# A change to a kernel

A Trainium2 kernel in raw Bass. Each change is traced through the code before it is run; then its result is given, and at the end why.

## The inputs

From the reference program:

~~~python
kernel_name = 'mk_vit_tower_cls_d2_tok_img1024_r4_85823e'
~~~

The reference program's inputs, by name, type and shape:

~~~text
x: float32 [8, 256, 64, 2]
cls_tok: float32 [1, 1, 256]
L0_tok_log_dt: float32 [256]
L0_tok_inv_A_real: float32 [256, 64]
L0_tok_A_imag: float32 [256, 64]
L0_tok_B_ri: float32 [256, 64, 2]
L0_attn_W_qkv: float32 [256, 768]
L0_attn_b_qkv: float32 [768]
L0_attn_W_proj: float32 [256, 256]
L0_attn_b_proj: float32 [256]
L0_ffn_Wr: float32 [256, 8]
L0_ffn_W1: float32 [8, 256, 384]
L0_ffn_W2: float32 [8, 384, 256]
L0_ffn_W3: float32 [8, 256, 384]
L1_attn_in_proj_w: float32 [768, 256]
L1_attn_in_proj_b: float32 [768]
L1_attn_out_proj_w: float32 [256, 256]
L1_attn_out_proj_b: float32 [256]
L1_attn_Qp_w: float32 [64, 256]
L1_attn_Qp_b: float32 [64]
L1_attn_Kp_w: float32 [64, 256]
L1_attn_Kp_b: float32 [64]
L1_attn_Vp_w: float32 [256, 256]
L1_attn_Vp_b: float32 [256]
L1_attn_lam: float32 []
L1_attn_ff1_w: float32 [1024, 256]
L1_attn_ff1_b: float32 [1024]
L1_attn_ff2_w: float32 [256, 1024]
L1_attn_ff2_b: float32 [256]
L1_attn_ln1_g: float32 [256]
L1_attn_ln1_b: float32 [256]
L1_attn_ln2_g: float32 [256]
L1_attn_ln2_b: float32 [256]
L1_ffn_w_gate: float32 [704, 256]
L1_ffn_w_up: float32 [704, 256]
L1_ffn_w_down: float32 [256, 704]
~~~

## The kernel

This version passes the check below. Parts that the changes do not touch are left out, as marked.

~~~python
import math
from contextlib import ExitStack
import concourse.bass as bass
from concourse import mybir
ALU = mybir.AluOpType
ACT = mybir.ActivationFunctionType
AX = mybir.AxisListType
F32 = mybir.dt.float32
I32 = mybir.dt.int32
ds = bass.ds
P = 128
BATCH = 8
HID = 256
SEQ = 256
NST = 64
TOK = HID + 1
KC = SEQ // P
TILES = BATCH * 2 + 1
CLS = TILES - 1
LN_EPS = 1e-5
class Steps:
    def __init__(self, eng, sem, per_unit=0):
        self.eng, self.sem, self.per = eng, sem, per_unit
        self.base, self.before, self.n = 0, 0, 0
    def begin(self):
        self.before, self.n = self.base + self.n, 0
    def unit(self, u):
        self.base, self.n = self.before + u * self.per, 0
# ... lines 29 to 31 left out
        self.base, self.n = self.before + units * self.per, 0
# ... lines 33 to 36 left out
    def wait(self):
        self.eng.wait_ge(self.sem, self.base + self.n)
# ... lines 39 to 49 left out
def bc(ap, axis, count):
    ap = ap.unsqueeze(axis)
    shape = list(ap.shape)
    shape[axis] = count
    return ap.broadcast_to(shape)
# ... lines 55 to 58 left out
    ts, stt = nc.vector.tensor_scalar, nc.vector.scalar_tensor_tensor
# ... lines 60 to 77 left out
def tokenizer(nc, mem, io, loads, sem, sb, pb):
    NB = 32
    NA = SEQ // NB
    HB = 16
# ... lines 82 to 85 left out
    h, ident = mem["h"], mem["ident"]
# ... lines 87 to 89 left out
    E = sb("tk_e", [P, 3, 2, P])
# ... lines 91 to 100 left out
    QB = sb("tk_qb", [P, 2, 2, HB, NB])
    KT = sb("tk_k", [P, NB, P])
    ps = pb("tk_ps", [P, 8, 512])
# ... lines 104 to 112 left out
    def grid(t, j):
        return t[:, 0:t.shape[1] // j * j].rearrange("p (h j) -> p h j", j=j)
# ... lines 115 to 118 left out
    with nc.Block() as block:
        @block.sync
        def _(sp):
# ... lines 122 to 128 left out
            sp.dma_start(ident[:, :], ident_in).then_inc(x_in, 16)
            sp.wait_ge(pst, 1)
            sp.dma_start(h[0:BATCH, CLS, :], cls_tok[0, 0, :].partition_broadcast(BATCH)).then_inc(cls_in, 16)
            for dst, src in loads:
                sp.dma_start(dst, src).then_inc(fetched, 16)
            sp.wait_ge(pst, 2)
            sp.dma_start(x_rows.rearrange("(t p) l -> p t l", p=P), bc(zero[:, :], 1, NT)).then_inc(emptied, 16)
# ... lines 136 to 139 left out
        def _(act):
            cp = nc.scalar.activation
            act.wait_ge(g_im, 1)
            cp(GP[:, 1], G[:, 1], ACT.Copy).then_inc(g_ps, 1)
            act.wait_ge(g_re, 1)
            cp(G[:, 0], GP[:, 0], ACT.Copy).then_inc(g_sb, 1)
            act.wait_ge(g_sb, 1)
            def first_step(k, p):
                cp(U[:, p].rearrange("p r h (c a) -> p r h c a", c=BATCH)[:, :, :, :, 0],
                   G[:, :, :, ds(k * HB, HB)].rearrange("p q c h -> p q h c"), ACT.Copy).then_inc(u_act, 1)
            def block_powers(k, p):
                cp(QB[:, p, :, :, :], Q[:, :, ds(k * HB, HB), :], ACT.Copy).then_inc(q_block, 1)
            def take(k, p):
                act.wait_ge(k_ps, k + 1)
                cp(KT[:, :, ds(k * HB, HB)].rearrange("p b h -> p h b"),
                   ps[:, p, :].rearrange("p (h b) -> p h b", b=NB), ACT.Copy).then_inc(k_sb, 1)
# ... lines 156 to 175 left out
        def _(pool):
# ... lines 177 to 181 left out
            nc.gpsimd.memset(mem["eye8"][:, :, :], 0.0).then_inc(eye, 1)
# ... lines 183 to 256 left out
        def _(dve):
# ... lines 258 to 283 left out
            def grow(m, j, lo, n, parts):
# ... lines 285 to 287 left out
                for q in parts:
                    a, b = grid(TR[:, q, 0:n * j], j), grid(TP[:, 0:n * j], j)
# ... lines 290 to 315 left out
            s(tt(tr[0], C[:, 0], bc(BP[:, 0], 1, BATCH), ALU.mult))
            s(tt(tr[1], C[:, 1], bc(BP[:, 1], 1, BATCH), ALU.mult))
# ... lines 318 to 330 left out
            def block_re(k, p, first):
# ... lines 332 to 334 left out
                for q, n, op in ((0, HB, ALU.add), (1, HV, ALU.subtract)):
# ... lines 336 to 338 left out
                    s(tt(a, bc(g[:, q], 3, NA - 1), bc(pa[:, 0], 2, BATCH), ALU.mult))
                    s(tt(b, bc(g[:, 1 - q], 3, NA - 1), bc(pa[:, 1], 2, BATCH), ALU.mult))
# ... lines 341 to 347 left out
            with dve.Fori(1, BLOCKS // 2) as i:
# ... lines 349 to 359 left out
        def _(pe):
            def products(k, p, first):
# ... lines 362 to 368 left out
                for i in range(HB):
                    for r in range(2):
                        for q in range(2):
                            rows = slice(q * NST, (q + 1) * NST)
                            last = nc.tensor.matmul(ps[rows, p, i * NB:(i + 1) * NB], U[rows, p, r, i, :],
                                                    QB[rows, p, r, i, :], start=(r == 0), stop=(r == 1))
# ... lines 375 to 377 left out
            with pe.Fori(1, BLOCKS // 2) as i:
# ... lines 379 to 382 left out
            for g in range(8):
                for j in range(4):
                    last = nc.tensor.transpose(ps[:, g, j * P:(j + 1) * P], KT[:, 4 * g + j, :], ident[:, :])
                last.then_inc(t_ps, 1)
def aggregate(nc, mem, tiles=range(TILES)):
    for t in tiles:
        nc.vector.bn_aggr(mem["mv"][:, t, :], mem["bn"][:, t, :])
def reciprocal_deviation(nc, pool, mem, s, ranges=(slice(0, TILES),)):
    mv, rstd, mhalf = mem["mv"], mem["rstd"], mem["mhalf"]
    for r in ranges:
        s(nc.gpsimd.tensor_scalar(rstd[:, r], mv[:, r, 1], LN_EPS, None, ALU.add))
        s(nc.gpsimd.memset(mhalf[:, r], -0.5))
    s.wait()
# ... lines 396 to 401 stand in the diff
        src, m, r = h[:, t, :], mv[:, t, 0:1], rstd[:, t:t + 1]
    else:
        src, m, r = h[:, ds(t, 1), :], mv[:, ds(t, 1), 0], rstd[:, ds(t, 1)]
    return nc.vector.tensor_scalar(out, src, m, r, ALU.subtract, ALU.mult)
def logit(c):
    return math.log(c / (1 - c))
def band_steps(nc, s, S, T):
    ts = nc.vector.tensor_scalar
# ... lines 410 to 423 left out
def banded_attention(nc, mem, w, loads, sem, sb, pb):
    h, ident = mem["h"], mem["ident"]
# ... lines 426 to 429 left out
    xT = sb("ba_xT", [P, 2, KC, TOK])
# ... lines 431 to 435 left out
    S = sb("ba_s", [P, 2, 2, TOK])
    T = sb("ba_t", [P, 4, 2, TOK])
    E = sb("ba_e", [P, 2, 2, TOK])
# ... lines 439 to 448 left out
    ps = pb("ba_ps", [P, 8, 512])
    XB, QB, KB, VB, CB, YB = 0, 1, 3, 5, 6, 7
    names = ("xn_ready", "x_ps", "xt_ready", "xc_ready", "q_ps", "k_ps", "qk_sb", "v_ps", "v_sb", "s_ps",
             "s_sb", "max_ready", "e_ready", "pt_ps", "pt_sb", "o_ps", "on_ready", "ot_ps", "ot_sb", "y_ps", "y_free",
             "h_done", "hb_ready", "vst", "pst", "xct_ps", "xct_sb", "fetched",
# ... lines 454 to 457 left out
    with nc.Block() as block:
        @block.sync
        def _(sp):
            for dst, src in loads:
                sp.dma_start(dst, src).then_inc(z["fetched"], 16)
            sp.wait_ge(z["fetched"], 16 * len(loads))
        @block.gpsimd
        def _(pool):
            clear_spent(pool, mem)
            s = Steps(pool, z["pst"])
# ... lines 468 to 471 left out
            def front(u, p):
                if not isinstance(u, int):
                    pool.wait_ge(z["k_ps"], u - 1)
                nc.gpsimd.tensor_copy(xT[:, p, :, 0:1], xTc[:, :, ds(u, 1)]).then_inc(z["xc_ready"], 1)
            def with_bias(u, p):
                if not isinstance(u, int):
                    pool.wait_ge(z["h_done"], u - 1)
                nc.gpsimd.tensor_tensor(hb[:, p], h[:, ds(2 * u, 2), :], bc(w["bp"][:, :], 1, 2), ALU.add
# ... lines 480 to 487 left out
            with pool.Fori(1, BATCH // 2) as i:
# ... lines 489 to 492 left out
            s(nc.gpsimd.tensor_tensor(qm[:, :, :, :], bc(qc[:, :, :], 3, BATCH),
                                      bc(mem["eye8"][:, :, :], 1, KC), ALU.mult))
# ... lines 495 to 497 left out
        def _(act):
            act.wait_ge(z["xct_ps"], 1)
            nc.scalar.activation(xTc[:, :, :], ps[:, YB, 0:KC * BATCH].rearrange("p (k b) -> p k b", k=KC),
                                 ACT.Copy).then_inc(z["xct_sb"], 1)
            def queries(u, p):
                act.wait_ge(z["x_ps"], u + 1)
                nc.scalar.activation(xT[:, p, :, 1:TOK], ps[:, XB, :].rearrange("p (k t) -> p k t", k=KC),
                                     ACT.Copy).then_inc(z["xt_ready"], 1)
                act.wait_ge(z["q_ps"], u + 1)
                for m in range(KC):
                    nc.scalar.activation(qT[:, p, m, :], ps[:, QB + m, 0:TOK], ACT.Identity,
                                         bias=w["bqk"][:, m:m + 1]).then_inc(z["qk_sb"], 1)
                    nc.scalar.activation(qc[:, m, ds(u, 1)], ps[:, QB + m, 0:1], ACT.Identity,
                                         bias=w["bqk"][:, m:m + 1])
            def keys(u):
                act.wait_ge(z["k_ps"], u + 1)
                for m in range(KC):
                    nc.scalar.activation(kT[:, ds(u, 1), m, :], ps[:, KB + m, 0:TOK], ACT.Identity,
                                         bias=w["bqk"][:, KC + m:KC + m + 1]).then_inc(z["qk_sb"], 1)
# ... lines 517 to 520 left out
            def turned_out(u):
                act.wait_ge(z["ot_ps"], u + 1)
                nc.scalar.activation(oT[:, :, :], ps[:, KB + 1, :].rearrange("p (m q) -> p m q", m=KC),
                                     ACT.Copy).then_inc(z["ot_sb"], 1)
            def body(u, p, first, more):
                act.wait_ge(z["s_ps"], u + 1)
                nc.scalar.activation(S[:, p], ps[:, QB:QB + 2, 0:TOK], ACT.Copy, scale=SCALE
                                     ).then_inc(z["s_sb"], 1)
                if not first:
                    probs(u - 1)
                if more:
                    queries(u + 1, 1 - p)
                if not first:
                    turned_out(u - 1)
                act.wait_ge(z["max_ready"], u + 1)
                for t in range(2):
                    nc.scalar.activation(E[:, p, t, :], S[:, p, t, :], ACT.Exp, bias=nm[:, p, t:t + 1],
                                         accum_out=sums[:, p, t:t + 1]).then_inc(z["e_ready"], 1)
                if more:
                    keys(u + 1)
# ... lines 541 to 552 left out
            nc.scalar.activation(ptc[:, 0:2, :], ps[:, KB, 0:2 * BATCH].rearrange("p (c b) -> p c b", c=2),
                                 ACT.Copy).then_inc(z["ptc_sb"], 1)
# ... lines 555 to 557 left out
            nc.scalar.activation(oTc[:, :, :], ps[:, VB, 0:KC * BATCH].rearrange("p (m b) -> p m b", m=KC),
                                 ACT.Copy).then_inc(z["oc_sb"], 1)
        @block.vector
        def _(dve):
            s = Steps(dve, z["vst"], 16)
# ... lines 563 to 573 left out
            normalise(nc, mem, CLS, xnc[:, :]).then_inc(z["xn_ready"], 1)
            def front(u):
                if not isinstance(u, int) or u:
                    dve.wait_ge(z["x_ps"], u)
                normalise(nc, mem, 2 * u, xn[:, 0, :])
                normalise(nc, mem, 2 * u + 1, xn[:, 1, :]).then_inc(z["xn_ready"], 1)
# ... lines 580 to 608 left out
            def body(u, p, first, more):
                s.base, s.n = s.before + (0 if first else (BAND + FINISH) * u - FINISH), 0
                if more:
                    front(u + 1)
                dve.wait_ge(z["s_sb"], u + 1)
                band_steps(nc, s, S[:, p], [T[:, j] for j in range(4)])
                if not first:
                    output(u - 1, 1 - p)
                banded_scores(nc, s, S[:, p], [T[:, j] for j in range(4)])
                nc.vector.tensor_reduce(nm[:, p, :], S[:, p], AX.X, ALU.max, negate=True
                                        ).then_inc(z["max_ready"], 1)
                if more:
                    values(u + 1)
                if not first:
                    add(u - 1, 1 - p)
                assert s.n == BAND + (0 if first else FINISH)
# ... lines 625 to 655 left out
        def _(pe):
            pe.wait_ge(z["xn_ready"], 1)
# ... lines 658 to 661 left out
            def turn(u):
                pe.wait_ge(z["xn_ready"], u + 2)
                for k in range(KC):
                    for t in range(2):
                        last = nc.tensor.transpose(ps[:, XB, k * 2 * P + t * P:k * 2 * P + (t + 1) * P],
                                                   xn[:, t, k * P:(k + 1) * P], ident[:, :])
                last.then_inc(z["x_ps"], 1)
# ... lines 669 to 768 left out
            for m in range(KC):
                for b in range(BATCH):
                    dst = ps[:, VB, m * BATCH + b:m * BATCH + b + 1]
# ... lines 772 to 788 left out
        last = nc.tensor.matmul(out, lhs[a], rhs[b], start=start and i == 0,
                                stop=stop and i == 2)
    return last
NE, HD = 8, 384
# ... lines 793 to 795 left out
def routed_experts(nc, mem, w, d, loads, sem, sb, pb):
    h, ident = mem["h"], mem["ident"]
# ... lines 798 to 803 left out
    top = sb("ex_top", [P, TILES, 8])
# ... lines 805 to 810 left out
    before = sb("ex_before", [P, P])
# ... lines 812 to 815 left out
    base = sb("ex_base", [P, NE])
# ... lines 817 to 826 left out
    xT = sb("ex_xT", [P, 2, KC, P])
    sl = sb("ex_sl", [P, 2, HD])
    hid = sb("ex_hid", [P, 2, HD])
# ... lines 830 to 834 left out
    ps = pb("ex_ps", [P, 8, 512])
    LB, RB = 2, 3
    XB, GB, UB, TB, YB = 0, 2, 4, 6, 7
# ... lines 838 to 847 left out
    with nc.Block() as block:
        @block.sync
        def _(sp):
            for dst, src in loads:
                sp.dma_start(dst, src).then_inc(z["fetched"], 16)
# ... lines 853 to 866 left out
        def _(pool):
            clear_spent(pool, mem)
            s = Steps(pool, z["pst"])
            reciprocal_deviation(nc, pool, mem, s)
            pool.sem_inc(z["norm_ready"], 1)
# ... lines 872 to 878 left out
            s(g.affine_select(out=valid[:, CLS:TILES], in_=valid[:, CLS:TILES], compare_op=ALU.is_ge, fill=0.0,
                              base=BATCH - 1, pattern=[[0, 1]], channel_multiplier=-1))
# ... lines 881 to 899 left out
        def _(act):
            cp = nc.scalar.activation
            for u in range(BATCH + 1):
                act.wait_ge(z["x_ps"], u + 1)
# ... lines 904 to 906 left out
                cp(xs[:, u % 2, :, 0:cols], ps[:, XB + u % 2, :].rearrange("p (k t) -> p k t", k=KC)[:, :, 0:cols],
                   ACT.Copy).then_inc(z["xs_ready"], 1)
            act.wait_ge(z["d_ready"], 1)
            cp(wt[:, :, :], wt[:, :, :], ACT.Exp).then_inc(z["ex_ready"], 1)
            def turned(t):
# ... lines 912 to 916 left out
            def result(t):
# ... lines 918 to 920 left out
                cp(y[:, t % 3, :], ps[:, YB, 0:SEQ], ACT.Copy).then_inc(z["y_ready"], 1)
            turned(0)
            for t in range(NT):
# ... lines 924 to 926 left out
                cp(sl[:, t % 2, :], ps[:, GB + t % 2, 0:HD], ACT.Silu).then_inc(z["sl_ready"], 1)
# ... lines 928 to 933 left out
        def _(dve):
            tt, ts, stt = nc.vector.tensor_tensor, nc.vector.tensor_scalar, nc.vector.scalar_tensor_tensor
            s = Steps(dve, z["vst"])
            s(nc.vector.memset(lg[:, :, NE:NE + 6], LOW))
            s(nc.vector.memset(rep[:, :, 2:8], LOW))
            dve.wait_ge(z["norm_ready"], 1)
            for u in range(BATCH):
                normalise(nc, mem, 2 * u, xn[:, 2 * u, :])
                normalise(nc, mem, 2 * u + 1, xn[:, 2 * u + 1, :]).then_inc(z["xn_ready"], 1)
            normalise(nc, mem, CLS, xn[:, CLS, :]).then_inc(z["xn_ready"], 1)
# ... lines 944 to 1008 left out
            def hidden(t):
                dve.wait_ge(z["u_ps"], t + 1)
                dve.wait_ge(z["sl_ready"], t + 1)
                if t >= 2:
                    dve.wait_ge(z["ht_ps"], t - 1)
                tt(hid[:, t % 2, :], sl[:, t % 2, :], ps[:, UB + t % 2, 0:HD], ALU.mult).then_inc(z["hid_ready"], 1)
            def turned(t):
# ... lines 1016 to 1037 left out
        def _(pe):
            mm = nc.tensor.matmul
            def turn(u):
                pe.wait_ge(z["xn_ready"], u + 1)
                if u >= 2:
                    pe.wait_ge(z["xs_ready"], u - 1)
                rows, tiles = (BATCH, 1) if u == BATCH else (P, 2)
                for t in range(tiles):
                    for k in range(KC):
                        last = nc.tensor.transpose(ps[:, XB + u % 2, k * 2 * P + t * P:k * 2 * P + t * P + rows],
                                                   xn[0:rows, 2 * u + t, k * P:(k + 1) * P],
                                                   ident[0:rows, 0:rows])
                last.then_inc(z["x_ps"], 1)
# ... lines 1051 to 1079 left out
            def up(t, m, e):
                bank, done = ((GB, "g_ps"), (UB, "u_ps"))[m]
# ... lines 1082 to 1118 left out
def fused_attention(nc, mem, w, loads, sem, sb, pb):
    ident, zt = mem["ident"], mem["z"]
    NH, DH, R, KEEP, FILL = 16, 16, 64, 51, 5
# ... lines 1122 to 1129 left out
    xT = sb("fa_xT", [P, KC, TOK])
# ... lines 1131 to 1149 left out
    E = sb("fa_e", [P, 2, 2, TOK])
# ... lines 1151 to 1153 left out
    top = sb("fa_top", [P, 8])
# ... lines 1155 to 1166 left out
    hm = sb("fa_hm", [P, NC4, NH])
# ... lines 1168 to 1177 left out
    ps = pb("fa_ps", [P, 8, 512])
    SB, PB, CB, FB = 0, 4, 6, 7
# ... lines 1180 to 1205 left out
    with nc.Block() as block:
        @block.sync
        def _(sp):
            for dst, src in loads:
                sp.dma_start(dst, src).then_inc(z["fetched"], 16)
            sp.wait_ge(z["fetched"], 16 * len(loads))
        @block.gpsimd
        def _(pool):
            clear_spent(pool, mem)
            s = Steps(pool, z["pst"])
# ... lines 1216 to 1220 left out
            pool.sem_inc(z["norm_ready"], 1)
# ... lines 1222 to 1237 left out
            def base(u):
                pool.wait_ge(z["xn_ready"], u + 2)
                g.tensor_tensor(zt[:, ds(2 * u, 2), :], xn[:, :, :], bc(sbo[:, :], 1, 2), ALU.add
                                ).then_inc(z["zb_ready"], 1)
            def class_column(u):
                pool.sem_inc(z["pool_go"], 1)
                g.tensor_copy(xT[:, :, 0:1], xTc[:, :, ds(u, 1)]).then_inc(z["xc_ready"], 1)
# ... lines 1245 to 1263 left out
            def body(u, p, first, more):
                for sl in range(SLOTS):
                    if sl == 1 and more:
                        base(u + 1)
                        pool.wait_ge(z["f_free"], f_before(u, 1, first, more))
                        class_column(u + 1)
                    if sl == 5 and not first:
                        sparse_sum(u - 1, 1 - p)
                    if more and FRONT.get(sl - 1, "")[:1] == "k":
                        low_keys(u + 1, 1 - p, int(FRONT[sl - 1][1]))
                    if sl:
                        pool.wait_ge(z["e_ready"], u * SLOTS + sl + 1)
                        if sl == 1 and not first:
                            pool.wait_ge(z["ctx_done"], u)
                        pool.sem_inc(z["pool_go"], 1)
                        g.tensor_copy(e0[:, p, :, sl - 1], E[:, (p + sl) % 2, :, 0]).then_inc(z["e0_done"], 1)
                class_part(u, p)
# ... lines 1281 to 1298 left out
            step(g.tensor_tensor(q2m[:, :, :], bc(q2c[:, :], 2, BATCH), mem["eye8"][0:R, :, :], ALU.mult))
# ... lines 1300 to 1309 left out
        def _(act):
            cp = nc.scalar.activation
            act.wait_ge(z["norm_ready"], 1)
            cp(sg[:, 1:2], w["lam"][:, :], ACT.Exp, scale=-1.0).then_inc(z["ast"], 1)
# ... lines 1314 to 1344 left out
            def convert_keys(u, p, c):
                act.wait_ge(z["km_ready"], 4 * u + c + 1)
                cp(khl[0][:, p, c, 0:TOK], km[:, c % 2, :], ACT.Copy).then_inc(z["kh_done"], 1)
# ... lines 1348 to 1355 left out
            def body(u, p, first, more):
                for sl in range(SLOTS):
# ... lines 1358 to 1377 left out
                    for t in range(2):
                        dst = E2[:, t, 0:TOK] if sl == 0 else E[:, par, t, :]
# ... lines 1380 to 1401 left out
            cp(pt2c[0:1, 2, :], ps[0:1, PB + 1, 2 * BATCH:3 * BATCH], ACT.Copy).then_inc(z["ptc_sb"], 1)
# ... lines 1403 to 1405 left out
            cp(ptc[0:1, 2, :], ps[0:1, PB, 2 * P:3 * P], ACT.Copy).then_inc(z["ptc_sb"], 1)
        @block.vector
        def _(dve):
            tt, ts, stt = nc.vector.tensor_tensor, nc.vector.tensor_scalar, nc.vector.scalar_tensor_tensor
            s = Steps(dve, z["vst"], 0)
# ... lines 1411 to 1422 left out
            dve.wait_ge(z["norm_ready"], 1)
            normalise(nc, mem, CLS, xnc[:, :]).then_inc(z["xn_ready"], 1)
            def front(u):
# ... lines 1426 to 1430 left out
                normalise(nc, mem, 2 * u + 1, xn[:, 1, :]).then_inc(z["xn_ready"], 1)
            def values(u, t, before):
                dve.wait_ge(z["f_ps"], before + 1)
                dst = v[:, ds(u, 1), t, :] if t < 2 else vc[:, ds(u, 1), :]
                tt(dst, ps[:, FB, :], w["bv"][:, :], ALU.add).then_inc(z["f_free"], 1)
# ... lines 1436 to 1619 left out
        def _(pe):
            mm = nc.tensor.matmul
            pe.wait_ge(z["xn_ready"], 1)
# ... lines 1623 to 1626 left out
            def front_step(u, name, before):
                if not isinstance(before, int) or before:
                    pe.wait_ge(z["f_free"], before)
                if name == "x":
                    pe.wait_ge(z["xn_ready"], u + 2)
# ... lines 1632 to 1653 left out
            def scores(u, sl, p, first):
# ... lines 1655 to 1663 left out
                for t in range(2):
# ... lines 1665 to 1668 left out
                    else:
                        c, j = divmod(sl - 1, 4)
                        rows = slice(32 * j, 32 * j + 2 * DH)
# ... lines 1672 to 1698 left out
            def weighted(u, sl, p, before=None):
# ... lines 1700 to 1707 left out
                for t in range(2):
                    for c in range(2):
                        cols = slice(SEQ, 2 * SEQ) if sl == 2 else slice(hd * DH, (hd + 1) * DH)
                        rhs = v[:, img, c, cols] if isinstance(img, int) else v[:, ds(img, 1), c, cols]
                        dst = (ps[:, FB, t * SEQ:(t + 1) * SEQ] if sl == 2 else
# ... lines 1713 to 1733 left out
            def body(u, p, first, more):
                for sl in range(SLOTS):
                    b = f_before(u, sl, first, more)
                    scores(u, sl, p, first)
                    if more and sl in FRONT and sl not in LATE:
                        front_step(u + 1, FRONT[sl], b)
                    if not first or sl >= 2:
                        turn_probs(u, sl, p)
                    if not first or sl >= 3:
                        weighted(u, sl, p, b)
                    if more and sl in LATE:
                        front_step(u + 1, FRONT[sl], b)
                    if not first and sl == 4:
                        turn_context(u - 1, b)
                    if not first and sl == 6:
                        project(b)
# ... lines 1750 to 1771 left out
            for n_done, (j, rows, src, bank, name, probs, width, out) in enumerate((
# ... lines 1773 to 1781 left out
                for m in range(KC):
                    feats = slice(j * SEQ + m * P, j * SEQ + (m + 1) * P)
                    for b in range(BATCH):
                        dst = ps[:, out, (m * BATCH + b) * width:(m * BATCH + b + 1) * width]
# ... lines 1786 to 1796 left out
def feed_forward(nc, mem, w, weights, own, loads, sem, sb, pb):
    h, zt, ident, mv, bn = mem["h"], mem["z"], mem["ident"], mem["mv"], mem["bn"]
    FF = 1024
    NF = FF // P
    x = sb("ff_x", [P, 2, SEQ])
    xT = sb("ff_xT", [P, 2, KC, P])
    hid = sb("ff_hid", [P, 2, NF, P])
# ... lines 1804 to 1814 left out
    ps = pb("ff_ps", [P, 8, 512])
    XB, HB, YB = 0, 2, 6
# ... lines 1817 to 1827 left out
    with nc.Block() as block:
        @block.sync
        def _(sp):
            for name, (dst, src) in zip(("f1_in", "f2_in"), weights):
                sp.dma_start(dst, src).then_inc(z[name], 16)
            for dst, src in own:
                sp.dma_start(dst, src).then_inc(z["own_in"], 16)
            for dst, src in loads:
                sp.dma_start(dst, src).then_inc(z["fetched"], 16)
# ... lines 1837 to 1839 left out
        def _(pool):
            clear_spent(pool, mem)
            s = Steps(pool, z["pst"])
            reciprocal_deviation(nc, pool, mem, s)
            pool.sem_inc(z["norm_ready"], 1)
# ... lines 1845 to 1876 left out
        def _(act):
            def turned(u, p):
                act.wait_ge(z["x_ps"], u + 1)
                nc.scalar.activation(xT[:, p], ps[:, XB + p, 0:2 * P].rearrange("p (k t) -> p k t", k=KC), ACT.Copy
                                     ).then_inc(z["xt_ready"], 1)
            def hidden(u, p):
                act.wait_ge(z["hid_ps"], u + 1)
                for f in range(NF):
                    nc.scalar.activation(hid[:, p, f, :], ps[:, HB + 2 * p + f // 4, (f % 4) * P:(f % 4 + 1) * P],
                                         ACT.Relu, bias=w["c1"][:, f:f + 1]).then_inc(z["hid_ready"], 1)
            def body(u, p, first, more):
                if more:
                    hidden(u + 1, 1 - p)
                if not isinstance(u, int) or u + 2 < TILES:
                    turned(u + 2, p)
# ... lines 1892 to 1896 left out
        def _(dve):
            s = Steps(dve, z["vst"])
            tt, ts = nc.vector.tensor_tensor, nc.vector.tensor_scalar
            def rows(u, p):
                s(ts(x[:, p, :], tile_of(zt, u), *((mv[:, u, 0:1], mem["rstd"][:, u:u + 1]) if isinstance(u, int)
                     else (mv[:, ds(u, 1), 0], mem["rstd"][:, ds(u, 1)])), ALU.subtract, ALU.mult))
                s.wait()
                s(tt(x[:, p, :], x[:, p, :], w["g1"][:, :], ALU.mult))
                s.wait()
                s(tt(x[:, p, :], x[:, p, :], w["b1"][:, :], ALU.add))
                s.wait()
                dve.sem_inc(z["x_ready"], 1)
# ... lines 1909 to 1931 left out
            def body(u, p, first, more):
                s.base = s.before + (0 if first else u * 10 - 4 - (3 if isinstance(u, int) and u == TILES - 1 else 0))
                if not first:
                    s.base += SCALED * parts_before(u)
                s.n = 0
                if not isinstance(u, int) or u + 2 < TILES:
                    dve.wait_ge(z["xb_ready"], u + 1)
                    dve.wait_ge(z["x_ps"], u + 1)
                    rows(u + 2, p)
                if has_part(u):
                    dve.wait_ge(z["fetched"], 16 * len(loads))
                    if not first:
                        dve.wait_ge(z["w_rounded"], u)
                    scaled(nc, s, part(u), wt[:, :, :], wm[:, :, :], wsc[:, :], wiv[:, :])
                    dve.sem_inc(z["w_scaled"], 1)
                sums(u, p)
                if not first:
                    finish(u - 1, 1 - p)
            dve.wait_ge(z["norm_ready"], 1)
            dve.wait_ge(z["own_in"], 16 * len(own))
            rows(0, 0)
            rows(1, 1)
            s.begin()
            pipelined(dve, TILES, body)
            s.base, s.n = s.before + 10 * TILES - 4 - 2 * 3 + SCALED * PARTS, 0
# ... lines 1957 to 1960 left out
        def _(pe):
            mm = nc.tensor.matmul
            def turn(u, p):
                pe.wait_ge(z["x_ready"], u + 1)
                if not isinstance(u, int) or u >= 2:
                    pe.wait_ge(z["xt_ready"], u - 1)
                for k in range(KC):
                    last = nc.tensor.transpose(ps[:, XB + p, k * P:(k + 1) * P], x[:, p, k * P:(k + 1) * P],
                                               ident[:, :])
                last.then_inc(z["x_ps"], 1)
            def hidden(u, p):
                pe.wait_ge(z["xt_ready"], u + 1)
                if not isinstance(u, int) or u >= 2:
                    pe.wait_ge(z["hid_ready"], (u - 1) * NF)
                for f in range(NF):
                    for k in range(KC):
                        last = mm(ps[:, HB + 2 * p + f // 4, (f % 4) * P:(f % 4 + 1) * P],
                                  w["f1"][:, k, f * P:(f + 1) * P], xT[:, p, k, :], start=(k == 0),
                                  stop=(k == KC - 1))
                last.then_inc(z["hid_ps"], 1)
            def body(u, p, first, more):
                if more:
                    hidden(u + 1, 1 - p)
                if not isinstance(u, int) or u + 2 < TILES:
                    turn(u + 2, p)
                pe.wait_ge(z["hid_ready"], (u + 1) * NF)
                if not isinstance(u, int) or u >= 2:
                    pe.wait_ge(z["y_read"], u - 1)
                for f in range(NF):
                    last = mm(ps[:, YB + p, 0:SEQ], hid[:, p, f, :], w["f2"][:, f, :], start=(f == 0),
                              stop=(f == NF - 1))
                last.then_inc(z["y_ps"], 1)
            turn(0, 0)
            turn(1, 1)
            pe.wait_ge(z["f1_in"], 16)
            hidden(0, 0)
            pe.wait_ge(z["f2_in"], 16)
            pipelined(pe, TILES, body)
BLK = 16
EXPO = 0x7F800000
SPREAD = 1.5 * 2.0 ** 22
def scaled(nc, s, src, t, m, sc, iv):
    ts, tt = nc.vector.tensor_scalar, nc.vector.tensor_tensor
    s(nc.vector.tensor_reduce(sc, src, AX.X, ALU.max, apply_absolute_value=True))
    s.wait()
    s(ts(sc, sc, 1.0 / 6.0, 1e-12, ALU.mult, ALU.max))
    s.wait()
    s(nc.vector.reciprocal(iv, sc))
    s.wait()
    s(ts(iv, iv, 1.0 - 2.0 ** -24, None, ALU.mult))
    s.wait()
    s(tt(t, src, bc(iv, 2, BLK), ALU.mult))
    s.wait()
    s(ts(m.bitcast(I32), t.bitcast(I32), EXPO, None, ALU.bitwise_and))
    s.wait()
    s(ts(m, m, 1.0, SPREAD, ALU.max, ALU.mult))
    s.wait()
def rounded(eng, s, q, t, m, sc):
    s(eng.tensor_tensor(t, t, m, ALU.add))
    s.wait()
    s(eng.tensor_tensor(t, t, m, ALU.subtract))
    s.wait()
    s(eng.tensor_tensor(q, t, bc(sc, 2, BLK), ALU.mult))
    s.wait()
SCALED, ROUNDED = 7, 3
def quantised_ffn(nc, mem, w, out, sem, sb, pb):
    h, ident = mem["h"], mem["ident"]
    HI = 704
    NH6 = -(-HI // P)
    HALF = HI // 2
    NBX, NBH = SEQ // BLK, HI // BLK
# ... lines 2032 to 2043 stand in the diff
    ht = sb("qf_ht", [P, 2, HI])
# ... lines 2045 to 2069 stand in the diff
        bank = ps[:, j % 8, :]
        if j < 6:
            g, a = divmod(j, 3)
            n = min(2 * P, HI - 2 * P * a)
            return [(wg[:, g, :, 2 * P * a:2 * P * a + n], bank.rearrange("p (k n) -> p k n", k=KC)[:, :, 0:n])]
        a = j - 6
        src = bank.rearrange("p (c r) -> p c r", c=2)
        if a < 2:
            return [(wd[:, 2 * a:2 * a + 2, :], src)]
        return [(wd[:, 4, :], src[:, 0, :]), (wd[0:64, 5, :], src[0:64, 1, :])]
    with nc.Block() as block:
        @block.sync
        def _(sp):
            with sp.Fori(0, BATCH) as b:
                sp.wait_ge(z["h_done"], 2 * b + 2)
                sp.dma_start(out[ds(b, 1), 1:TOK, :].rearrange("b (c p) l -> p (b c) l", p=P),
                             h[:, ds(2 * b, 2), :]).then_inc(z["stored"], 16)
            sp.wait_ge(z["h_done"], TILES)
            sp.dma_start(out[:, 0, :], h[0:BATCH, CLS, :]).then_inc(z["stored"], 16)
            sp.wait_ge(z["stored"], 16 * (BATCH + 1))
        @block.gpsimd
        def _(pool):
# ... lines 2092 to 2119 stand in the diff
                    for dst, src in turned_weights(j):
                        last = cp(dst, src, ACT.Copy)
                    last.then_inc(z["wt_act"], 1)
            def rows(u):
# ... lines 2124 to 2136 stand in the diff
                act.wait_ge(z["gate_ps"], u + 1)
                if started(u):
                    act.wait_ge(z["hid_done"], u)
# ... lines 2140 to 2152 stand in the diff
            s = Steps(dve, z["vst"])
            for j in range(9):
                if j % 2:
                    dve.wait_ge(z["wt_ps"], j + 1)
# ... lines 2157 to 2166 stand in the diff
                hu = h[:, u, :] if isinstance(u, int) else h[:, ds(u, 1), :]
# ... lines 2168 to 2180 stand in the diff
                     ps[:, GB + 2:GB + 4, 0:HALF], ALU.mult))
                s.wait()
# ... lines 2183 to 2197 stand in the diff
        def _(pe):
            mm = nc.tensor.matmul
            flat = raw[:, :, :].rearrange("p b k -> p (b k)")
            gu = flat[:, 0:2 * NH6 * SEQ].rearrange("p (g t n) -> p g t n", g=2, t=NH6)
            down = flat[:, 2 * NH6 * SEQ:2 * NH6 * SEQ + 2 * HI].rearrange("p (t n) -> p t n", t=2)
            for j in range(9):
                if j == 8:
                    pe.wait_ge(z["wt_act"], 1)
                for a in range(2):
                    for b in range(2):
                        dst = ps[:, j % 8, (a * 2 + b) * P:(a * 2 + b + 1) * P]
                        if j < 6:
                            src = gu[:, j // 3, 2 * (j % 3) + b, a * P:(a + 1) * P]
                        else:
                            c = 2 * (j - 6) + a
                            n = min(P, HI - c * P)
                            src = down[:, b, c * P:c * P + n]
                            dst = dst[0:n]
                        last = nc.tensor.transpose(dst, src, ident[:, :])
# ... lines 2217 to 2228 stand in the diff
                if not isinstance(u, int) or u:
                    pe.wait_ge(z["ht_ready"], u)
                for c in range(NH6):
                    n = min(P, HI - c * P)
                    last = nc.tensor.transpose(ps[0:n, TB + c // 4, (c % 4) * P:(c % 4 + 1) * P],
                                               hq[:, p, c * P:c * P + n], ident[:, :])
                last.then_inc(z["ht_ps"], 1)
            def project(u):
                pe.wait_ge(z["ht_ready"], u + 1)
                if not isinstance(u, int) or u:
                    pe.wait_ge(z["h_done"], u)
                for c in range(NH6):
                    n = min(P, HI - c * P)
                    last = mm(ps[:, YB, 0:SEQ], hT[0:n, c, :], wd[0:n, c, :], start=(c == 0), stop=(c == NH6 - 1))
                last.then_inc(z["y_ps"], 1)
            def body(u, p):
                pe.wait_ge(z["xt_ready"], u + 1)
                if started(u):
                    pe.wait_ge(z["sl_ready"], u)
                for g, name in ((0, "gate_ps"), (1, "up_ps")):
                    if g and started(u):
                        pe.wait_ge(z["hid_done"], u)
                    for a in range(2):
                        for k in range(KC):
                            last = mm(ps[:, GB + 2 * g + a, 0:HALF], xT[:, k, :],
                                      wg[:, g, k, a * HALF:(a + 1) * HALF], start=(k == 0), stop=(k == KC - 1))
                    last.then_inc(z[name], 1)
# ... lines 2256 to 2265 stand in the diff
                project(u)
def vision_tower(nc, d, out):
    with ExitStack() as top:
        stages = []
        def stage(build, *args):
            ctx, mine = ExitStack(), []
            def sem(name):
# ... lines 2273 to 2277 left out
            if stages:
                stages[-1][1].close()
            stages.append((mine, ctx))
        def allocators(ctx):
            return (lambda n, s, t=F32: ctx.enter_context(nc.sbuf_tensor(n, s, t)),
                    lambda n, s, t=F32: ctx.enter_context(nc.psum_tensor(n, s, t)))
        keep, _ = allocators(top)
# ... lines 2285 to 2291 stand in the diff
              "bo": keep("wf_bo", [P, SEQ]), "lam": keep("wf_lam", [P, 1])}
        load_f = [(wf["qk"][:, :, :], d["qk_strips"].rearrange("(k p) n -> p k n", p=P)),
                  (wf["qk2"][:, :, :], d["qk2"].rearrange("(k p) n -> p k n", p=P)),
                  (wf["v"][:, :, :], d["v12"].rearrange("(k p) n -> p k n", p=P)),
                  (wf["o"][:, :, :], d["out_proj"].rearrange("(k p) n -> p k n", p=P)),
                  (wf["bqk"][:, :], d["bqk_strips"]), (wf["bq2"][:, :], d["bqk2"]),
# ... lines 2298 to 2301 left out
        with ExitStack() as first:
# ... lines 2303 to 2310 left out
            stage(tokenizer, (d["x"], d["L0_tok_B_ri"], d["L0_tok_inv_A_real"], d["L0_tok_A_imag"],
                              d["L0_tok_log_dt"], d["cls_tok"], d["ident"], d["x_rows"]), load_a)
# ... lines 2313 to 2322 left out
        with ExitStack() as zh:
# ... lines 2324 to 2330 left out
            wq = {"raw": hold("wq_raw", [P, 280, BLK])}
# ... lines 2332 to 2346 left out
def layouts(inputs):
# ... lines 2348 to 2355 left out
    def turned(v):
# ... lines 2357 to 2363 left out
    d = {"qk_strips": strips(turned(in_w[:2 * SEQ])),
         "bqk_strips": turned(strips(in_b[:2 * SEQ]).reshape(8, P)),
         "qk2": turned(np.concatenate([a["L1_attn_Qp_w"], a["L1_attn_Kp_w"]])),
         "bqk2": turned(np.stack([a["L1_attn_Qp_b"], a["L1_attn_Kp_b"]])),
         "v12": turned(np.concatenate([in_w[2 * SEQ:], a["L1_attn_Vp_w"]])),
         "out_proj": turned(a["L1_attn_out_proj_w"]),
         "ffn_rows": np.concatenate([row_tiles(a["L1_ffn_" + n]) for n in ("w_gate", "w_up", "w_down")], axis=1),
         "ff1": turned(a["L1_attn_ff1_w"]), "ff2": turned(a["L1_attn_ff2_w"]),
         "ff1_b": turned(a["L1_attn_ff1_b"].reshape(-1, P)),
# ... lines 2373 to 2378 left out
         "ident": np.eye(P, dtype=np.float32)}
# ... lines 2380 to 2398 left out
~~~

## The check

Each version is built for the chip and then run in the instruction-level simulator with its race detector on. The run must end, and the outputs must be finite and agree with the reference within bounds. A version can fail by a data race, a semaphore race, a deadlock, NaN or inf, wrong values, a read of memory that it has not written, or a refusal by the build. The simulator fills memory that was never written with NaN and refuses most reads of bytes that still belong to an earlier tile. The race detector takes semaphore waits and drains, with what follows from them, as order. Queue order serves between TensorE's matmuls and transposes, except in the row-tile case below; on another engine it does not order a compute instruction's write after an earlier compute instruction's read, whatever the distance. It also counts as data races, when nothing orders them, two engines on one PSUM bank and 32-partition quadrant, reads included; two matmuls from different row tiles of one tiling mode into one bank and quadrant; and two Pool instructions in which different Q7 cores both read or both write the same 16 partitions, the cores being counted from each operand's start partition. A wait on an engine's compute instruction covers its earlier compute instructions. Most reads of SBUF or PSUM bytes last written under another tensor's name are refused, padding included.

## Change 1, to the kernel above

~~~diff
--- before.py
+++ after.py
@@ -396,6 +396,18 @@
     for r in ranges:
         s(nc.gpsimd.tensor_tensor(rstd[:, r], rstd[:, r], mhalf[:, r], ALU.pow))
     s.wait()
+def shift(nc, pool, mem, s):
+    s(nc.gpsimd.tensor_tensor(mem["nmr"][:, :], mem["mv"][:, :, 0], mem["rstd"][:, :], ALU.mult))
+    s.wait()
+    s(nc.gpsimd.tensor_scalar(mem["nmr"][:, :], mem["nmr"][:, :], -1.0, None, ALU.mult))
+    s.wait()
+def normalised(nc, mem, src, t, out):
+    rstd, nmr = mem["rstd"], mem["nmr"]
+    if isinstance(t, int):
+        src, r, b = src[:, t, :], rstd[:, t:t + 1], nmr[:, t:t + 1]
+    else:
+        src, r, b = src[:, ds(t, 1), :], rstd[:, ds(t, 1)], nmr[:, ds(t, 1)]
+    return nc.scalar.activation(out, src, ACT.Identity, bias=b, scale=r)
 def normalise(nc, mem, t, out):
     h, mv, rstd = mem["h"], mem["mv"], mem["rstd"]
     if isinstance(t, int):
@@ -2032,12 +2044,11 @@
     raw = w["raw"]
     wg = sb("qf_wg", [P, 2, KC, HI])
     wd = sb("qf_wd", [P, NH6, SEQ])
-    x = sb("qf_x", [P, SEQ])
+    x = sb("qf_x", [P, 2, SEQ])
     xt = sb("qf_xt", [P, 2, SEQ])
     xm = sb("qf_xm", [P, 2, SEQ])
-    xq = sb("qf_xq", [P, SEQ])
+    xq = sb("qf_xq", [P, 2, SEQ])
     xsc = sb("qf_xsc", [P, 2, NBX])
-    xiv = sb("qf_xiv", [P, NBX])
     xT = sb("qf_xT", [P, KC, P])
     sl = sb("qf_sl", [P, HI])
     hid = sb("qf_hid", [P, HI])
@@ -2045,25 +2056,31 @@
     hm = sb("qf_hm", [P, 2, HI])
     hq = sb("qf_hq", [P, 2, HI])
     hsc = sb("qf_hsc", [P, 2, NBH])
-    hiv = sb("qf_hiv", [P, NBH])
     hT = sb("qf_hT", [P, NH6, P])
     ps = pb("qf_ps", [P, 8, 512])
-    XB, GB, TB, YB = 0, 1, 5, 7
-    names = ("norm_ready", "vst", "pst", "wt_ps", "wt_act", "wt_dve", "xg_ready", "xq_ready", "x_ps",
+    DB, GB, TB, YB = 0, 1, 5, 7
+    XC = 2 * P
+    xmax, xiv = ps[:, DB, 0:NBX], ps[:, DB, NBX:2 * NBX]
+    hmax, hiv = ps[:, DB, 2 * NBX:2 * NBX + NBH], ps[:, DB, 2 * NBX + NBH:2 * (NBX + NBH)]
+    GRID = 6
+    names = ("norm_ready", "xn_ready", "vst", "pst", "wt_ps", "wt_act", "wt_dve", "xg_ready", "xq_ready", "x_ps",
              "xt_ready", "gate_ps", "up_ps", "sl_ready", "hid_done", "hg_ready", "hq_ready", "ht_ps", "ht_ready",
              "y_ps", "h_done", "stored", "pool_go", "dve_go")
     z = {n: sem("qf_" + n) for n in names}
     def tiles(eng, body):
         for u in range(2):
             body(u, u)
-        with eng.Fori(1, TILES // 2) as i:
+        with eng.Fori(1, TILES // 2 - 1) as i:
             for p in range(2):
                 body(2 * i + p, p)
-        body(TILES - 1, 0)
+        for u in range(TILES - 3, TILES):
+            body(u, u % 2)
     def started(u, lag=1):
         return not isinstance(u, int) or u >= lag
-    def more(u):
-        return not isinstance(u, int) or u + 1 < TILES
+    def more(u, ahead=1):
+        return not isinstance(u, int) or u + ahead < TILES
+    def without_rows(u):
+        return max(u - (TILES - 2), 0) if isinstance(u, int) else 0
     def blocks(t):
         return t.rearrange("p (b k) -> p b k", k=BLK)
     def turned_weights(j):
@@ -2092,28 +2109,37 @@
             clear_spent(pool, mem)
             s = Steps(pool, z["pst"])
             reciprocal_deviation(nc, pool, mem, s)
+            shift(nc, pool, mem, s)
             pool.sem_inc(z["norm_ready"], 1)
             def rows(u, p):
                 pool.wait_ge(z["xg_ready"], u + 1)
-                if started(u):
-                    pool.wait_ge(z["x_ps"], u)
-                rounded(nc.gpsimd, s, blocks(xq[:, :]), blocks(xt[:, p, :]), blocks(xm[:, p, :]), xsc[:, p, :])
+                if started(u, 2):
+                    pool.wait_ge(z["x_ps"], u - 1)
+                rounded(nc.gpsimd, s, blocks(xq[:, p, :]), blocks(xt[:, p, :]), blocks(xm[:, p, :]), xsc[:, p, :])
                 pool.sem_inc(z["xq_ready"], 1)
             def body(u, p):
-                s.base, s.n = s.before + 2 * ROUNDED * u, 0
-                if more(u):
-                    rows(u + 1, 1 - p)
+                s.base, s.n = s.before + 2 * ROUNDED * u - ROUNDED * without_rows(u), 0
+                if more(u, 2):
+                    rows(u + 2, p)
                 pool.wait_ge(z["hg_ready"], u + 1)
                 if started(u, 2):
                     pool.wait_ge(z["ht_ps"], u - 1)
                 rounded(nc.gpsimd, s, blocks(hq[:, p, :]), blocks(ht[:, p, :]), blocks(hm[:, p, :]), hsc[:, p, :])
                 pool.sem_inc(z["hq_ready"], 1)
             rows(0, 0)
+            rows(1, 1)
             s.begin()
             tiles(pool, body)
         @block.scalar
         def _(act):
             cp = nc.scalar.activation
+            def centred(u, p):
+                if started(u, 2):
+                    act.wait_ge(z["xg_ready"], u - 1)
+                normalised(nc, mem, h, u, x[:, p, :]).then_inc(z["xn_ready"], 1)
+            act.wait_ge(z["norm_ready"], 1)
+            centred(0, 0)
+            centred(1, 1)
             for j in range(9):
                 if j % 2 == 0:
                     act.wait_ge(z["wt_ps"], j + 1)
@@ -2124,13 +2150,15 @@
                 act.wait_ge(z["x_ps"], u + 1)
                 if not isinstance(u, int) or u:
                     act.wait_ge(z["up_ps"], u)
-                cp(xT[:, :, :], ps[:, XB, 0:2 * P].rearrange("p (k t) -> p k t", k=KC), ACT.Copy
+                cp(xT[:, :, :], ps[:, TB + 1, XC:XC + 2 * P].rearrange("p (k t) -> p k t", k=KC), ACT.Copy
                    ).then_inc(z["xt_ready"], 1)
-            def hidden(u):
+            def hidden(u, turned):
                 act.wait_ge(z["ht_ps"], u + 1)
                 if not isinstance(u, int) or u:
                     act.wait_ge(z["y_ps"], u)
                 cp(hT[:, 0:4, :], ps[:, TB, :].rearrange("p (k t) -> p k t", k=4), ACT.Copy)
+                if turned is not None:
+                    act.wait_ge(z["x_ps"], turned)
                 cp(hT[:, 4, :], ps[:, TB + 1, 0:P], ACT.Copy)
                 cp(hT[0:64, 5, :], ps[0:64, TB + 1, P:2 * P], ACT.Copy).then_inc(z["ht_ready"], 1)
             def body(u, p):
@@ -2140,13 +2168,16 @@
                 cp(sl[:, :].rearrange("p (a n) -> p a n", a=2), ps[:, GB:GB + 2, 0:HALF], ACT.Silu
                    ).then_inc(z["sl_ready"], 1)
                 if started(u, 2):
-                    hidden(u - 2)
+                    hidden(u - 2, u + 2 if more(u) else None)
                 if more(u):
                     rows(u + 1)
+                if more(u, 3):
+                    centred(u + 3, 1 - p)
             rows(0)
+            centred(2, 0)
             tiles(act, body)
-            hidden(TILES - 2)
-            hidden(TILES - 1)
+            hidden(TILES - 2, None)
+            hidden(TILES - 1, None)
         @block.vector
         def _(dve):
             tt, ts = nc.vector.tensor_tensor, nc.vector.tensor_scalar
@@ -2157,10 +2188,22 @@
                     for dst, src in turned_weights(j):
                         last = nc.vector.tensor_copy(dst, src)
                     last.then_inc(z["wt_dve"], 1)
+            def grid(src, t, m, top, sc, iv):
+                s(nc.vector.tensor_reduce(top, src, AX.X, ALU.max, apply_absolute_value=True))
+                s.wait()
+                s(ts(sc, top, 1.0 / 6.0, 1e-12, ALU.mult, ALU.max))
+                s.wait()
+                s(nc.vector.reciprocal(iv, sc))
+                s.wait()
+                s(nc.vector.scalar_tensor_tensor(t, src, 1.0 - 2.0 ** -24, bc(iv, 2, BLK), ALU.mult, ALU.mult))
+                s.wait()
+                s(ts(m.bitcast(I32), t.bitcast(I32), EXPO, None, ALU.bitwise_and))
+                s.wait()
+                s(ts(m, m, 1.0, SPREAD, ALU.max, ALU.mult))
+                s.wait()
             def rows(u, p):
-                s(normalise(nc, mem, u, x[:, :]))
-                s.wait()
-                scaled(nc, s, blocks(x[:, :]), blocks(xt[:, p, :]), blocks(xm[:, p, :]), xsc[:, p, :], xiv[:, :])
+                dve.wait_ge(z["xn_ready"], u + 1)
+                grid(blocks(x[:, p, :]), blocks(xt[:, p, :]), blocks(xm[:, p, :]), xmax, xsc[:, p, :], xiv)
                 dve.sem_inc(z["xg_ready"], 1)
             def add(u):
                 dve.wait_ge(z["y_ps"], u + 1)
@@ -2168,13 +2211,13 @@
                 s(tt(hu, hu, ps[:, YB, 0:SEQ], ALU.add))
                 s.wait()
                 dve.sem_inc(z["h_done"], 1)
-            STEPS = 2 * (SCALED + 1) + 1
+            STEPS = 2 * GRID + 2
             def body(u, p):
                 s.base, s.n = s.before + (STEPS * u - 2 if started(u, 2) else (STEPS - 1) * u), 0
-                if more(u):
-                    if started(u):
-                        dve.wait_ge(z["xq_ready"], u)
-                    rows(u + 1, 1 - p)
+                s.base -= GRID * without_rows(u)
+                if more(u, 2):
+                    dve.wait_ge(z["xq_ready"], u + 1)
+                    rows(u + 2, p)
                 dve.wait_ge(z["up_ps"], u + 1)
                 dve.wait_ge(z["sl_ready"], u + 1)
                 s(tt(hid[:, :].rearrange("p (a n) -> p a n", a=2), sl[:, :].rearrange("p (a n) -> p a n", a=2),
@@ -2183,15 +2226,15 @@
                 dve.sem_inc(z["hid_done"], 1)
                 if started(u, 2):
                     dve.wait_ge(z["hq_ready"], u - 1)
-                scaled(nc, s, blocks(hid[:, :]), blocks(ht[:, p, :]), blocks(hm[:, p, :]), hsc[:, p, :], hiv[:, :])
+                grid(blocks(hid[:, :]), blocks(ht[:, p, :]), blocks(hm[:, p, :]), hmax, hsc[:, p, :], hiv)
                 dve.sem_inc(z["hg_ready"], 1)
                 if started(u, 2):
                     add(u - 2)
-            dve.wait_ge(z["norm_ready"], 1)
             rows(0, 0)
+            rows(1, 1)
             s.begin()
             tiles(dve, body)
-            s.base, s.n = s.before + STEPS * TILES - 2 - (SCALED + 1), 0
+            s.base, s.n = s.before + STEPS * TILES - 2 - 2 * GRID, 0
             add(TILES - 2)
             add(TILES - 1)
         @block.tensor
@@ -2217,12 +2260,12 @@
                 last.then_inc(z["wt_ps"], 1)
             pe.wait_ge(z["wt_act"], 5)
             pe.wait_ge(z["wt_dve"], 4)
-            def turn(u):
+            def turn(u, p):
                 pe.wait_ge(z["xq_ready"], u + 1)
                 if not isinstance(u, int) or u:
                     pe.wait_ge(z["xt_ready"], u)
                 for k in range(KC):
-                    last = nc.tensor.transpose(ps[:, XB, k * P:(k + 1) * P], xq[:, k * P:(k + 1) * P], ident[:, :])
+                    last = nc.tensor.transpose(ps[:, TB + 1, XC + k * P:XC + (k + 1) * P], xq[:, p, k * P:(k + 1) * P], ident[:, :])
                 last.then_inc(z["x_ps"], 1)
             def turn_hidden(u, p):
                 pe.wait_ge(z["hq_ready"], u + 1)
@@ -2256,10 +2299,10 @@
                 if started(u, 2):
                     turn_hidden(u - 2, p)
                 if more(u):
-                    turn(u + 1)
+                    turn(u + 1, 1 - p)
                 if started(u, 2):
                     project(u - 2)
-            turn(0)
+            turn(0, 0)
             tiles(pe, body)
             for u in (TILES - 2, TILES - 1):
                 turn_hidden(u, u % 2)
@@ -2285,7 +2328,7 @@
         mem = {"h": keep("h", [P, TILES, SEQ]), "ident": keep("ident", [P, P]),
                "mv": keep("mv", [P, TILES, 2]), "bn": keep("bn", [P, TILES, 6]),
                "rstd": keep("rstd", [P, TILES]), "mhalf": keep("mhalf", [P, TILES]),
-               "eye8": keep("eye8", [P, BATCH, BATCH])}
+               "eye8": keep("eye8", [P, BATCH, BATCH]), "nmr": keep("nmr", [P, TILES])}
         wf = {"qk": keep("wf_qk", [P, KC, 8 * P]), "qk2": keep("wf_qk2", [P, KC, P]),
               "v": keep("wf_v", [P, KC, 2 * SEQ]), "o": keep("wf_o", [P, KC, SEQ]),
               "bqk": keep("wf_bqk", [P, 8]), "bq2": keep("wf_bq2", [64, 2]), "bv": keep("wf_bv", [P, 2 * SEQ]),
~~~

### Trace

1. The hunks, in order.
 - `shift`/`normalised`: Pool computes `nmr` = -mean*rstd; ScalarE forms h*rstd+nmr.
 - Buffers: `x` and `xq` become double; `xiv` and `hiv` leave SBUF. `XB` disappears. `DB=0` names PSUM bank 0, holding `xmax`, `xiv`, `hmax`, `hiv`. The turned x goes to bank `TB+1`=6, columns 256:512. Semaphore `xn_ready` is new.
 - `tiles`: Fori(1, 7), then 14, 15, 16 unrolled; `more(u, ahead)`, `without_rows`.
 - Pool: `shift`, rows two tiles ahead, new step bases.
 - ScalarE: `centred` before the weight copies and three tiles ahead; `rows` reads bank 6; `hidden` gains an `x_ps` wait.
 - VectorE: `grid` replaces `scaled`, with scratch in bank 0; the `norm_ready` wait goes; `STEPS` = 14.
 - TensorE: `turn(u, p)` writes bank 6.
 - `mem` gains `nmr`.

2. `nmr`: who writes it before ScalarE reads? Pool runs `reciprocal_deviation`, ending in `s.wait()`, then two `shift` operations, each followed by `s.wait()`, then `pool.sem_inc(z["norm_ready"], 1)`. ScalarE has `act.wait_ge(z["norm_ready"], 1)` before `centred(0, 0)`. All [P, TILES] are written. Bias and scale are [P,1] pointer operands, which the Trainium skill's ScalarE page allows. Closed by that wait.

3. Loop ranges. TILES = 17, so `TILES // 2 - 1` = 7: i = 1..6, u = 2..13, then 14, 15, 16 with p = 0, 1, 0. The largest symbolic u is 13, and 13+3 = 16 is a real tile, so `more` returning true there is right. At 14, `more(14, 3)` is false and `more(14, 2)` is true (tile 16). VectorE's and Pool's rows are absent in bodies 15 and 16.

4. Step counts. VectorE body: grid 6, product 1, grid 6, add 1 = 14 = `2 * GRID + 2`. Bodies 0 and 1 lack the add: base 13 at u=1; 14*2-2 = 26 at u=2. `without_rows(16)` = 1 subtracts 6 for body 15. The end is 14*17-2-12. Pool: 6 per body, minus 3 at u=16. These agree.

5. `x` double buffer. `centred(u+3, 1-p)` overwrites the slot of tile u+1 after `xg_ready >= u+2`, which VectorE raises after grid of tile u+1. At u=0, tile 3 waits for `xg_ready` 2, given by `rows(1, 1)` before the loop. VectorE body 0 needs `xn_ready` 3, given by `centred(2, 0)`, itself waiting for `xg_ready` 1. No cycle there.

6. `xq`, `xt`, `xm`, `xsc`. VectorE `rows(u+2)` waits `xq_ready >= u+1`, so Pool has finished tile u in that slot. Pool `rows(u+2)` waits `x_ps >= u+1`, so `turn(u)` has read that `xq` slot. Closed.

7. Bank 6, shared by turned x and hidden chunks 4 and 5. Can TensorE write it while ScalarE reads? Middle trip u=5:
 - TensorE body 5 starts with `xt_ready >= 6`, so ScalarE `rows(5)` has read bank 6. `turn_hidden(3)` waits `ht_ready >= 3`, so `hidden(2)` is done. Then `turn(6)` writes and raises `x_ps` to 7.
 - ScalarE `hidden(3, 7)` reads bank 5 first, then waits `x_ps >= 7` before bank 6. `project(3)` writes bank 7 only.
 - At u=16 there is no turn, and `turned` is None; `turn_hidden(15)` waits `ht_ready >= 15`, after `hidden(14)`.
 Ordered on both sides.

8. Does that new wait close a cycle? `turn(6)` needs `xq_ready` 7, from Pool body 4, fed by VectorE body 4, fed by `centred(6)` in ScalarE body 3. ScalarE body 5 needs nothing from itself. No deadlock.

9. `grid` operands. `scalar_tensor_tensor` takes `src` from SBUF and `bc(iv, 2, BLK)` from PSUM: one PSUM tensor input, legal. PSUM writes are fp32. Multiplying `src` by 1-2^-24 before `iv` moves the factor and changes only last-place rounding. Fine in kind.

10. Bank 0 at start-up. Previously it was `XB`, first used by TensorE's `turn(0)` after `pe.wait_ge(z["wt_act"], 5)`. Now VectorE uses it. Who else uses bank 0? The weight transposes write `ps[:, j % 8, ...]`, so j=0 and j=8 land there. ScalarE copies even j, so it reads bank 0 for j=0 and j=8 (`src = bank.rearrange(...)` into `wd[:, 4, :]` and `wd[0:64, 5, :]`).

11. What orders VectorE's first bank-0 write after those? VectorE's loop waits only at odd j; the last wait is `wt_ps >= 8` for j=7 in bank 7. Then it calls `rows(0, 0)`: `dve.wait_ge(z["xn_ready"], 1)`, then `tensor_reduce(top, ...)` with `top` = `ps[:, 0, 0:16]`. `xn_ready` 1 comes from `centred(0, 0)`, issued by ScalarE before its weight loop. So neither wait covers j=8.

12. TensorE, meanwhile, raises `wt_ps` to 8 after j=7, waits `wt_act >= 1`, and transposes j=8 into `ps[:, 0, 0:512]`. ScalarE then waits `wt_ps >= 9` and reads bank 0. The `wt_act >= 5` wait sits on TensorE after this loop and constrains TensorE only. Could the removed `norm_ready` wait have covered it? No, that comes from Pool, which does not follow the weights. The VectorE lines between the weight loop and `rows(0, 0)` are all printed, in the kernel or the diff, and hold no `wt_act` wait nor `wt_ps >= 9`.

13. So VectorE's writes and reads of columns 0:32 of bank 0 are unordered with TensorE's j=8 write of columns 0:512, and with ScalarE's read. Even disjoint columns would be a bank conflict per the PSUM page of the Trainium skill; here the bytes overlap as well. Wrong `wd` values or a wrong `xmax` may follow, but the unordered access is there on every schedule. `rows(1, 1)` repeats it; body 0 comes later, behind `up_ps`.

14. Weighing: steps 2 to 9 close; steps 10 to 13 leave a missing order on bank 0 between VectorE scratch and the ninth weight transpose. The race detector should report it early in this stage, before any output is compared. The forecast is a data race.

Verdict before the run: it fails with a data race (chance of passing: 4 in 100).

### Result

The version failed with a data race.

~~~text
PsumBankConflict: PSUM bank conflict (core 0): DVE WRITE(qf_ps) and the earlier Activation READ(qf_ps) both use PSUM bank 0, partitions 0-31, and nothing orders them: the earlier instruction is Activation instruction #974 and engine DVE is only synchronized with Activation instructions through #972.
Prior Instruction I-12845 : ACT Activation wait:S[qf_wt_ps]>=1 out=[dt.float32@qf_wg_set:[[2816, 128], [704, 2], [1, 256]]] in=[dt.float32@qf_ps_set:[[4096, 128], [1, 512]], 0, 1, 0] func=ActivationFunctionType.Copy  update:S[qf_wt_act]++1
Current Instruction I-13000 : DVE TensorReduce wait:S[qf_xn_ready]>=1 out=[dt.float32@qf_ps_set:[[4096, 128], [1, 16]]] in=[dt.float32@qf_x_set:[[512, 128], [16, 16], [1, 16]]] op=AluOpType.max axis=AxisListType.X apply_absolute_value=True  update:S[qf_vst]++1
~~~

## Trying a fix

Steps 11 to 13 found the missing order. The message catches ScalarE's j=0 copy (`qf_wt_ps`>=1, #974), a bank-0 reader that step 10 lists; VectorE's TensorReduce waits only `qf_xn_ready`>=1, reaching #972. VectorE needs `wt_act` 5, covering the j=0 and j=8 copies.

~~~diff
--- before.py
+++ after.py
@@ -2231,4 +2231,5 @@
                 if started(u, 2):
                     add(u - 2)
+            dve.wait_ge(z["wt_act"], 5)
             rows(0, 0)
             rows(1, 1)
~~~

ScalarE raises `wt_act` once for each even j, so 5 follows its j=8 copy, which itself waited for TensorE's ninth transposes. Both bank-0 users are then behind the wait. Nothing in ScalarE's weight loop needs `rows(0, 0)`, and `centred(0, 0)` and `centred(1, 1)` wait for no VectorE count, so no cycle arises. Step counts stay unchanged. The remaining risk is a hidden fault or the rounding changed by `normalised` and `grid`; a pass is likely. Chance of passing: 88 in 100.

The patched version passed the check.

The run confirms that waiting for `wt_act` 5 restores the order on bank 0, and the check found no second fault; the patched version was not run on a chip. The patch cures the fault. Scratch stays in bank 0, but the first two `grid` calls can no longer overlap ScalarE's last weight copies. Keeping `xmax` and `xiv` in SBUF would also mend those calls, at the price of part of the change.

## Why change 1 failed

The check counts accesses by two engines to one PSUM bank and quadrant as a race when nothing orders them, reads included. Before the change `xiv` was in SBUF, and bank 0's next user, TensorE's `turn(0)`, came after `wt_act` 5 and `wt_dve` 4.

A chip is exposed too (not run): the PSUM page says such overlap raises `PSUM_COLLISION` with wrong or dropped data, and the scratch can overwrite unread weights in columns 0:32.

The trace in hindsight. The forecast was right, and step 11 decided it. The last clause of step 13 is false: body 0 calls `rows(2, 0)`, which writes bank 0, before its `up_ps` wait. What orders that call after the weights in the failing version is `xn_ready` 3, from `centred(2, 0)`, which ScalarE issues after its weight copies.

Steps 12 and 13 followed only the j=8 write and read. The j=0 copy, which step 10 listed, was tested by no later step. It is open as well: TensorE's first wait on that copy, `wt_act >= 1`, stands after j=7, so VectorE's wait for `wt_ps` 8 does not carry it.

The patched version keeps the handshakes of steps 5 to 8 unchanged, and it passed.

To carry over. When a change moves scratch into a PSUM bank, list every earlier user of that bank in the stage, set-up loops with computed bank indices included, and find for each the wait on the new engine that covers its last read or write.
